# A change to a kernel

A Trainium2 kernel in raw Bass. Each change is traced through the code before it is run; then its result is given, and at the end why.

## The inputs

From the reference program:

~~~python
kernel_name = 'mk_decoder_preln_d2_seqx_r8_9c5384'
~~~

The reference program's inputs, by name, type and shape:

~~~text
x: float32 [16, 56, 256]
ctx_1024: float32 [16, 1500, 128]
L0_attn_Wq: float32 [256, 256]
L0_attn_bq: float32 [256]
L0_attn_Wk: float32 [256, 256]
L0_attn_bk: float32 [256]
L0_attn_Wv: float32 [256, 256]
L0_attn_bv: float32 [256]
L0_attn_Wo: float32 [256, 256]
L0_attn_bo: float32 [256]
L0_attn_alibi_slopes: float32 [16]
L0_xattn_Wq: float32 [256, 2048]
L0_xattn_Wk: float32 [128, 2048]
L0_xattn_Wv: float32 [128, 2048]
L0_xattn_Wo: float32 [2048, 256]
L0_xattn_gq: float32 [128]
L0_xattn_gk: float32 [128]
L0_ffn_factors: float32 [8, 256, 256]
L0_ffn_bias: float32 [256]
L1_attn_W_Q: float32 [256, 256]
L1_attn_W_K: float32 [128, 256]
L1_attn_W_V: float32 [128, 256]
L1_attn_W_O: float32 [256, 256]
L1_xattn_Wq: float32 [256, 256]
L1_xattn_bq: float32 [256]
L1_xattn_Wk: float32 [128, 256]
L1_xattn_bk: float32 [256]
L1_xattn_Wv: float32 [128, 256]
L1_xattn_bv: float32 [256]
L1_xattn_Wkv_dca: float32 [128, 512]
L1_xattn_bkv_dca: float32 [512]
L1_xattn_qn_w: float32 [16]
L1_xattn_qn_b: float32 [16]
L1_xattn_kn_w: float32 [16]
L1_xattn_kn_b: float32 [16]
L1_xattn_kn_dca_w: float32 [16]
L1_xattn_kn_dca_b: float32 [16]
L1_xattn_Wo: float32 [256, 256]
L1_xattn_bo: float32 [256]
L1_ffn_gate_w: float32 [16, 256]
L1_ffn_w1: float32 [16, 64, 256]
L1_ffn_w2: float32 [16, 256, 64]
L1_ffn_w3: float32 [16, 64, 256]
L1_ffn_ws_gate: float32 [256, 256]
L1_ffn_ws_up: float32 [256, 256]
L1_ffn_ws_down: float32 [256, 256]
L1_ffn_shared_gate_w: float32 [1, 256]
~~~

## The kernel

This version passes the check below. Parts that the changes do not touch are left out, as marked.

~~~python
from contextlib import ExitStack
import numpy as np
import concourse.bass as bass
from concourse import mybir
from concourse.alu_op_type import AluOpType as ALU
ACT = mybir.ActivationFunctionType
AX = mybir.AxisListType
F32 = mybir.dt.float32
F32R = mybir.dt.float32r
U32 = mybir.dt.uint32
P = 128
B, S, D = 16, 56, 256
R = 2 * S
NT = B // 2
G = 2
SL = 64
H, HD = 16, 16
HM = 8
KC = D // P
# ... lines 20 to 24 left out
NDCA = 16
XD = 128
E, FI = 16, 64
FA = E * FI + D
EW = FA // FI
CHUNK = 3
CREDIT = 6
ACC = [8, 0, 0] + [8] * (CT - 3)
# ... lines 33 to 43 left out
class Step:
    def __init__(self, sem, n=1):
        self.sem, self.n = sem, n
    def credit(self, eng):
        eng.sem_inc(self.sem, CREDIT * self.n)
    def done(self, index):
        return (index + 1 + CREDIT) * self.n
def wait(eng, step, index):
    eng.wait_ge(step.sem, step.done(index))
# ... lines 53 to 69 left out
def build(nc, a, out):
    ctx = ExitStack()
    with ctx:
# ... lines 73 to 77 left out
        def step(name, n=1):
            s = Step(sem(name), n)
            by_engine[name.split("_")[0]].append(s)
            return s
        PS = ctx.enter_context(nc.psum_tensor("PS", [P, 8, 512], F32))
        x = sb("x", [P, NT, D])
        ident = sb("ident", [P, P])
# ... lines 85 to 91 left out
        eidx = sb("eidx", [P, E])
# ... lines 93 to 106 left out
        lnst = sb("lnst", [P, G, 6])
        lnmv = sb("lnmv", [P, G, 2])
        lnve = sb("lnve", [P, G])
        lnrs = sb("lnrs", [P, G])
        xn = sb("xn", [P, G, D])
        xT = sb("xT", [P, G, KC, R])
# ... lines 113 to 119 left out
        def region(start, size):
            used[start] = 0
            def take(*shape):
                n = int(np.prod(shape))
                at = start + used[start]
# ... lines 125 to 143 left out
        th = take(G, FA)
        hm = take(G, FA)
        hT = take(G, FA // P, R)
        lg = take(G, H + 1)
        le = take(G, H)
        lm = take(G, 1)
        top = take(G, 8)
        topi = sb("topi", [P, G, 8], U32)
        topf = take(G, 8)
        tw = take(G, 4)
        hot = take(G, 2, E)
        comb = take(G, EW)
# ... lines 156 to 158 left out
        w13 = take(KC, 2, FA)
        w2 = take(FA // P, D)
        wr = take(KC, E + 1)
# ... lines 162 to 250 left out
        sp_out = sem("sp_out")
        pool_init = sem("pool_init")
        pe_beat, dve_beat, pool_beat = sem("pe_beat"), sem("dve_beat"), sem("pool_beat")
        dve_setup = sem("dve_setup")
        dve_x = step("dve_x")
        dve_stats, dve_aggr, dve_xn = step("dve_stats"), step("dve_aggr"), step("dve_xn")
        pool_ve, pool_rs = step("pool_ve"), step("pool_rs")
        pe_xT, act_xT = step("pe_xT"), step("act_xT")
        pe_y = step("pe_y")
# ... lines 260 to 293 left out
        act_q1, dve_q1m, dve_kmd = step("act_q1"), step("dve_q1m", 2), step("dve_kmd", 2)
        act_yh, pe_vd, dve_vd = sem("act_yh"), sem("pe_vd"), sem("dve_vd")
        pe_k1, act_k1c, act_k1s, dve_k1ss = step("pe_k1"), step("act_k1c"), step("act_k1s"), step("dve_k1ss")
        pool_k1v, pool_k1r, dve_k1n, pe_k1T, act_k1T = (
            step("pool_k1v"), step("pool_k1r"), step("dve_k1n"), step("pe_k1T"), step("act_k1T"))
        act_v, pe_zs, dve_zr = step("act_v"), step("pe_zs"), step("dve_zr")
        act_scrap = step("act_scrap")
        act_t = step("act_t")
        sp_moe = sem("sp_moe")
# ... lines 303 to 310 stand in the diff
        @block.sync
        def _(sp):
            for s in by_engine["sp"]:
                s.credit(sp)
            sp.dma_start(x[0:R, :, :], a["x"].rearrange("(j r) c -> r j c", r=R)).then_inc(sp_x, 16)
            for dst, name in ((ident, "ident"), (wq0, "wq0"), (wk0, "wk0"), (wv0, "wv0"), (bqk0, "bqk0")):
                sp.dma_start(dst[:], a[name]).then_inc(sp_w0, 16)
            sp.dma_start(bv0, a["bv0"]).then_inc(sp_w0, 16)
            for dst, name in ((hmask, "hmask"), (causal, "causal"), (rel, "rel"), (zsel, "zsel"), (wo0, "wo0"), (cosT, "cosT"), (sinT, "sinT"), (eidx, "eidx")):
                sp.dma_start(dst[:], a[name]).then_inc(sp_w0, 16)
            sp.dma_start(rows[0:P:32, :], a["rows"]).then_inc(sp_w0, 16)
            sp.dma_start(slopes[:, :], a["slopes"].partition_broadcast(P)).then_inc(sp_w0, 16)
            for dst, name in ((wq_x0, "wq_x0"), (wkT_x0, "wkT_x0"), (wvT_x0, "wvT_x0"), (wo_x0, "wo_x0"),
                              (wk_x0, "wk_x0"), (gqk, "gqk"), (lncol, "lncol"), (bvcol, "bvcol")):
                sp.dma_start(dst[:], a[name]).then_inc(sp_wx0, 16)
            def context(X):
                def part(b, c):
                    span = slice(c * CHUNK * CR, (c + 1) * CHUNK * CR)
                    sp.dma_start(cxT[:, span], a["ctxT"][b, :, span]).then_inc(sp_cxT[c].sem, 16)
                def part_rows(b, c):
                    span = slice(c * CHUNK * CR, (c + 1) * CHUNK * CR)
                    sp.dma_start(cxn[0:CR, c * CHUNK:(c + 1) * CHUNK, :],
                                 a["ctx"][b, span, :].rearrange("(t r) c -> r t c", r=CR)).then_inc(sp_cxn[c].sem, 16)
                def parts(b):
                    for c in range(CT // CHUNK):
                        wait(sp, act_chi, (X * B + b - 1) * (CT // CHUNK) + c)
                        wait(sp, dve_clo, (X * B + b - 1) * (CT // CHUNK) + c)
                        part(b, c)
                def parts_rows(b):
                    for c in range(CT // CHUNK):
                        wait(sp, pe_pv, (X * B + b - 1) * CT + CHUNK * c + CHUNK - 1)
# ... lines 342 to 347 left out
                parts(1)
                with loop(sp, 1, B - 1) as b:
                    parts(b + 1)
# ... lines 351 to 354 left out
            wait(sp, pe_qt, 4 * NT - 1)
            context(0)
            wait(sp, dve_ot, B - 1)
            sp.dma_start(factors, a["factors"]).then_inc(sp_fac, 16)
            for dst, name in ((wq_x1, "wq_x1"), (wkv_d, "wkv_d"), (wo_x1, "wo_x1"), (ydT, "ydT"),
                              (wk_x1, "wk_x1"), (wv_x1, "wv_x1")):
                sp.dma_start(dst, a[name]).then_inc(sp_wx1, 16)
            for dst, name in ((bq_x1, "bq_x1"), (bkv_d, "bkv_d"), (bk_x1[:, :], "bk_x1")):
                sp.dma_start(dst, a[name].partition_broadcast(P)).then_inc(sp_wx1, 16)
            for dst, name in ((wq1, "wq1"), (wk1, "wk1"), (wv1, "wv1"), (wo1, "wo1")):
                sp.dma_start(dst, a[name]).then_inc(sp_w1, 16)
            wait(sp, pe_y, NT + 2 * ROWS_AT[3] + 1)
            sp.dma_start(wop_a, a["wop_x1"][:, 0:3]).then_inc(sp_wop, 16)
            sp.wait_ge(act_whi, 4)
            sp.wait_ge(dve_wlo, 2)
            sp.dma_start(wop_x1[3], a["wop_x1"][:, 3]).then_inc(sp_wop, 16)
            wait(sp, dve_x, 5 * NT - 1)
            context(1)
# ... lines 373 to 381 stand in the diff
                s.credit(pe)
            def norm_T(js, L, bank=0):
                for g, j in enumerate(js):
                    wait(pe, dve_xn, L + j)
                    wait(pe, act_xT, L + j - 1)
                    for k in range(KC):
                        ins = pe.transpose(PS[:, bank, k * R:(k + 1) * R], xn[0:R, g, k * P:(k + 1) * P],
                                           ident[0:R, 0:R])
                    ins.then_inc(pe_xT.sem, 1)
            def project(left, right, row, bank, ready=None):
                if row is not None:
                    at = slice(32 * row, 32 * row + 1)
                    pe.matmul(PS[0:R, bank, 0:D], ones[at, 0:R], rows[at, :], start=True, stop=False)
                if ready is not None:
                    wait(pe, *ready)
                for n, (le, ri) in enumerate(zip(left, right)):
                    ins = pe.matmul(PS[0:R, bank, 0:D], le, ri, start=(row is None and n == 0), stop=(n == len(left) - 1))
                ins.then_inc(pe_y.sem, 1)
            def self_scores(js, U, J, ready):
                for g, j in enumerate(js):
# ... lines 402 to 404 left out
                    wait(pe, dve_x, J + j - G)
# ... lines 406 to 451 left out
            def front_0(js):
                norm_T(js, 0)
                for g, j in enumerate(js):
                    wait(pe, act_xT, j)
# ... lines 456 to 468 left out
            def tiles(i, more):
                js = [i * G + g for g in range(G)]
                self_scores(js, 0, 0, [(act_q, 0), (dve_km0, 0)])
                self_values(js, wv0, D)
                if more:
                    front_0([j + G for j in js])
                else:
                    norm_T(range(G), NT)
                self_probabilities_T(js, 0, lambda j: (dve_p, j))
                self_weighted(js, 0)
                context_out(js, 0, SA, wo0, 0)
# ... lines 480 to 644 left out
            def tiles(i, more):
                js = [i * G + g for g in range(G)]
                def between():
                    if more:
                        norm_T([j + G for j in js], NT)
# ... lines 650 to 703 left out
            def front_1(js, first):
                norm_T(js, 2 * NT + 6 if first else 3 * NT)
                L = 2 * NT + 6 if first else 3 * NT
# ... lines 707 to 761 left out
            wait(pe, dve_x, 3 * NT - 1)
            def dca_queries(js):
                norm_T(js, 4 * NT)
                for g, j in enumerate(js):
                    wait(pe, act_xT, 4 * NT + j)
# ... lines 767 to 777 left out
            def tiles(i, more):
                js = [i * G + g for g in range(G)]
                self_scores(js, NT, 3 * NT, [(dve_km1, 0)])
                self_values(js, wv1, P)
                if more:
                    front_1([j + G for j in js], False)
                else:
                    dca_queries(range(G))
                self_probabilities_T(js, NT, lambda j: (act_e, NT + j))
                self_weighted(js, NT)
                context_out(js, NT, SA, wo1, None)
                if not more:
                    dca_queries_T(range(G))
# ... lines 791 to 793 left out
            def tiles(i, more):
                js = [i * G + g for g in range(G)]
                for g, j in enumerate(js):
                    wait(pe, act_q1, j)
                    wait(pe, dve_kmd, j)
                    wait(pe, dve_x, 4 * NT + j - G)
                    for b in range(2):
                        for m in range(KC):
                            at = m * HM * NDCA
                            ins = pe.matmul(PS[SL * b:SL * b + SL, S_BANKS[g][0], at:at + HM * NDCA],
                                            DCA.qT[:, g, m, S * b:S * b + SL], DCA.Km[:, g, b, m], start=True, stop=True,
                                            skip_group_check=True)
# ... lines 806 to 808 left out
                for g, j in enumerate(js):
                    wait(pe, act_e, 2 * NT + j)
                    wait(pe, act_cT, 2 * NT + j - G)
                    for m in range(KC):
                        ins = pe.transpose(PS[:, S_BANKS[g][1], m * P:(m + 1) * P], DCA.Z[:, g, m * P:(m + 1) * P], ident[:, :])
                    ins.then_inc(pe_pTd.sem, 1)
                for g, j in enumerate(js):
                    wait(pe, act_pTd, j)
                    for b in range(2):
                        for m in range(KC):
                            ins = pe.matmul(PS[SL * b:SL * b + SL, S_BANKS[g][0], m * HM * HV:(m + 1) * HM * HV],
                                            DCA.PT[:, g, m, SL * b:SL * b + SL], DCA.va[:, 2 * j + b, m, :],
                                            start=True, stop=True, skip_group_check=True)
# ... lines 822 to 829 left out
            pe.wait_ge(dve_wlo, 3)
            wait(pe, dve_x, 5 * NT - 1)
            pe.wait_ge(pool_init, 19)
            pe.matmul(PS[:, 4, 0:QW], ident[:, :], un, start=True, stop=True)
            cross_attention(1)
            pe.wait_ge(sp_wop, 2 * 16)
            for j in range(NT):
                wait(pe, dve_ot, B + 2 * j + 1)
                wait(pe, dve_x, 5 * NT + j - 2)
# ... lines 839 to 895 stand in the diff
                s.credit(act)
            def norm_T(js, L, to=xT, bank=0):
                for g, j in enumerate(js):
                    wait(act, pe_xT, L + j)
                    act.copy(to[:, g], PS[:, bank, 0:KC * R].rearrange("p (k r) -> p k r", k=KC))\
                       .then_inc(act_xT.sem, 1)
            def self_values(js, U, pairs):
                for g, j in enumerate(js):
                    wait(act, pe_v, U + j)
                    for e in range(2):
                        at = slice(SL * e, SL * e + S)
                        v = PS[at, Q_BANKS[g], 0:2 * pairs * HD].rearrange("p (b a d) -> p b a d", b=2, a=pairs)
                        ins = act.copy(SA.va[at, g, :, 0:pairs, e * HV:e * HV + HD], v)
                    ins.then_inc(act_va.sem, 1)
            def self_exponentials(js, U, scale):
                for g, j in enumerate(js):
                    z = SA.Z[:, g, :, 0:S]
                    wait(act, dve_z, U + j)
                    if U == 0:
                        act.activation(z, z, ACT.Tanh, scale=1.0 / (30.0 * HD ** 0.5)).then_inc(act_tanh.sem, 1)
                        wait(act, act_tanh, j)
                    act.activation(z, z, ACT.Exp, scale=30.0 if U == 0 else scale).then_inc(act_e.sem, 1)
            def self_probabilities_T(js, U):
                for g, j in enumerate(js):
                    for n in range(2):
                        act.wait_ge(pe_pT.sem, pe_pT.done(U + j) - 1 + n)
                        act.copy(SA.PT[:, g, 4 * n:4 * n + 4, :], PS[:, S_BANKS[g][n], :].rearrange("p (h q) -> p h q", h=4))\
                           .then_inc(act_pT.sem, 1)
            def context_out(js, U, V, bias):
                for g, j in enumerate(js):
# ... lines 926 to 931 left out
                    else:
                        act.copy(to, c).then_inc(act_cT.sem, 1)
# ... lines 934 to 940 left out
            def tiles(i, more):
                js = [i * G + g for g in range(G)]
                after = [j + G for j in js]
                self_values(js, 0, PAIRS)
                if more:
                    norm_T(after, 0)
                else:
                    norm_T(range(G), NT)
                self_exponentials(js, 0, None)
                if more:
                    queries_0(after)
                self_probabilities_T(js, 0)
                context_out(js, 0, SA, bv0)
# ... lines 954 to 963 left out
            def squares(b, t, half):
                K = b * CT + t
                for n in (0, 1) if half == 0 else (2, 3):
# ... lines 967 to 971 left out
                    else:
                        wait(act, pool_vek, K - 2)
                        done = b * sum(ACC) + sum(ACC[:t]) + 4 * (n // 2)
# ... lines 975 to 1101 left out
            def tiles(i, more):
                js = [i * G + g for g in range(G)]
                def between():
                    if more:
                        norm_T([j + G for j in js], NT)
                for u in range(4 * G + 2):
                    if u < 4 * G:
                        n, k4 = u % 4, 4 * js[0] + u
                        wait(act, pe_qx, k4)
                        wait(act, dve_ssa, k4 - 4)
                        act.activation(sq_a[0:R, n * 512:(n + 1) * 512], PS[0:R, 1 + n, :], ACT.Square)\
                           .then_inc(act_sqa.sem, 1)
                    if u == 4 * G:
                        between()
                    if u >= 2:
                        n, k4 = (u - 2) % 4, 4 * js[0] + u - 2
                        wait(act, pe_qhT, k4)
                        wait(act, pe_qt, k4 - 4)
                        act.copy(qhT[:, 4 * n:4 * n + 4, :], PS[:, 5 + n % 2, 0:4 * R].rearrange("p (h r) -> p h r", h=4))\
                           .then_inc(act_qhT.sem, 1)
# ... lines 1122 to 1132 left out
            act.copy(y_heads.rearrange("p b (h t) -> p b h t", h=HM),
                     ydT.rearrange("p (b t) -> p b t", b=B).unsqueeze(2).broadcast_to([P, B, HM, NDCA])).then_inc(act_yh, 1)
# ... lines 1135 to 1139 left out
            act.copy(w_hi[:, 0:D], wk_x1).then_inc(act_whi, 1)
            act.wait_ge(dve_setup, 22)
            act.copy(b_hi, bk_x1[0:1, :]).then_inc(act_whi, 1)
            act.copy(ones_r, ones[0:1, :]).then_inc(act_whi, 1)
# ... lines 1144 to 1147 left out
            for n in range(2):
                act.wait_ge(pe_kdT, n + 1)
                act.activation(kTd[:, :, n * P:(n + 1) * P], PS[:, 1, 0:KC * P].rearrange("p (m r) -> p m r", m=KC),
                               ACT.Identity, scale=lncol[:, 4:5], bias=lncol[:, 5:6]).then_inc(act_kd, 1)
# ... lines 1152 to 1158 left out
            def dca_queries_T(js):
                for g, j in enumerate(js):
                    wait(act, pe_q1T, j)
                    wait(act, dve_q1m, j - G)
                    act.activation(DCA.qT[:, g, :, 0:R], PS[:, Q_BANKS[g], 0:KC * R].rearrange("p (m r) -> p m r", m=KC),
                                   ACT.Identity, scale=lncol[:, 0:1], bias=lncol[:, 1:2]).then_inc(act_q1.sem, 1)
            def tiles(i, more):
                js = [i * G + g for g in range(G)]
                self_values(js, NT, PAIRS // 2)
                if more:
                    norm_T([j + G for j in js], 3 * NT)
                else:
                    norm_T(range(G), 4 * NT)
                self_exponentials(js, NT, D ** -0.5)
                if not more:
                    dca_query_squares(range(G))
                self_probabilities_T(js, NT)
                context_out(js, NT, SA, None)
                if not more:
                    dca_queries_T(range(G))
            with loop(act, 0, NT // G - 1) as i:
                tiles(i, True)
            tiles(NT // G - 1, False)
            def tiles(i, more):
                js = [i * G + g for g in range(G)]
                after = [j + G for j in js]
                if more:
                    norm_T(after, 4 * NT)
                for g, j in enumerate(js):
                    wait(act, dve_z, 2 * NT + j)
                    act.activation(DCA.Z[:, g, :], DCA.Z[:, g, :], ACT.Exp, scale=HD ** -0.5).then_inc(act_e.sem, 1)
                for g, j in enumerate(js):
                    wait(act, pe_pTd, j)
                    act.copy(DCA.PT[:, g], PS[:, S_BANKS[g][1], 0:KC * P].rearrange("p (m q) -> p m q", m=KC))\
                       .then_inc(act_pTd.sem, 1)
                if more:
                    dca_query_squares(after)
                context_out(js, 2 * NT, DCA, bvcol)
                if more:
                    dca_queries_T(after)
            with loop(act, 0, NT // G - 1) as i:
                tiles(i, True)
# ... lines 1201 to 1230 stand in the diff
                s.credit(dve)
            def norm(js, L, J):
                for g, j in enumerate(js):
                    if J > 0:
                        wait(dve, dve_x, J - NT + j)
                    dve.bn_stats(lnst[0:R, g, :], x[0:R, j, :]).then_inc(dve_stats.sem, 1)
                for g, j in enumerate(js):
                    wait(dve, dve_stats, L + j)
                    dve.sem_inc(dve_beat, 1)
                    dve.bn_aggr(lnmv[0:R, g, :], lnst[0:R, g, :]).then_inc(dve_aggr.sem, 1)
                for g, j in enumerate(js):
                    wait(dve, pool_rs, L + j)
                    wait(dve, pe_xT, L + j - G)
                    dve.tensor_scalar(xn[0:R, g, :], x[0:R, j, :], lnmv[0:R, g, 0:1], lnrs[0:R, g:g + 1],
                                      ALU.subtract, ALU.mult).then_inc(dve_xn.sem, 1)
            def head_sel(T):
                return hmask[:, :].unsqueeze(2).broadcast_to([P, HM, T])
            def less_largest(js, U, V, banks, largest, z):
                for g, j in enumerate(js):
                    s = banks(g).rearrange("p m (h t) -> p m h t", h=HM)
                    wait(dve, pe_s, U + j)
                    top_of = largest[:, g, :].rearrange("p (m h) -> p m h", m=KC)
                    dve.tensor_reduce(top_of, s, AX.X, ALU.max).then_inc(dve_mx.sem, 1)
                    wait(dve, dve_mx, U - NT + j)
                    dve.tensor_tensor(z(g), s, top_of.unsqueeze(3).broadcast_to([P, KC, HM, V.T]), ALU.subtract)\
                       .then_inc(dve_z.sem, 1)
            def normal_context(js, U, V):
                for g, j in enumerate(js):
                    wait(dve, pe_o, U + j)
                    o = PS[:, S_BANKS[g][0], 0:H * HV].rearrange("p (h d) -> p h d", h=H)
                    dve.reciprocal(V.rc[:, g, :], o[:, :, HD]).then_inc(dve_rc.sem, 1)
                    wait(dve, dve_rc, U + j)
                    if U == NT:
                        dve.tensor_tensor(V.cx[:, g, :].rearrange("p (h m d) -> p m h d", h=HM, m=KC),
                                          o[:, :, 0:HD].rearrange("p (m h) d -> p m h d", m=KC),
                                          V.rc[:, g, :].rearrange("p (m h) -> p m h", m=KC).unsqueeze(3)
                                          .broadcast_to([P, KC, HM, HD]), ALU.mult).then_inc(dve_cx.sem, 1)
# ... lines 1268 to 1273 left out
            def add_rows(js, J, banks=(2, 2)):
                for g, j in enumerate(js):
                    wait(dve, pe_y, J + j)
                    dve.tensor_tensor(x[0:R, j, :], x[0:R, j, :], PS[0:R, banks[g], 0:D], ALU.add).then_inc(dve_x.sem, 1)
# ... lines 1278 to 1281 left out
            dve.tensor_tensor(abias[:, :, :], rel[:, :].unsqueeze(1).broadcast_to([P, H, S]),
                              slopes[:, :].unsqueeze(2).broadcast_to([P, H, S]), ALU.mult).then_inc(dve_setup, 1)
# ... lines 1284 to 1293 left out
            def tiles(i, more):
                js = [i * G + g for g in range(G)]
                after = [j + G for j in js]
                if more:
                    norm(after, 0, 0)
                else:
                    norm(range(G), NT, NT)
                for g, j in enumerate(js):
                    wait(dve, pe_s, j)
                    dve.tensor_tensor(SA.Z[:, g, :, 0:S].rearrange("p (m h) t -> p m h t", m=KC),
                                      self_banks(g).rearrange("p m (h t) -> p m h t", h=HM),
                                      abias[:, :, :].rearrange("p (m h) t -> p m h t", m=KC), ALU.add).then_inc(dve_z.sem, 1)
                for g, j in enumerate(js):
                    wait(dve, act_e, j)
                    z = SA.Z[:, g, :, 0:S]
                    dve.tensor_tensor(z, z, causal[:, :].unsqueeze(1).broadcast_to([P, H, S]), ALU.mult)\
                       .then_inc(dve_p.sem, 1)
                if more:
                    masked_keys_0(after)
                normal_context(js, 0, SA)
                add_rows(js, 0, banks=(3, 6))
# ... lines 1315 to 1485 left out
            def tiles(i, more):
                js = [i * G + g for g in range(G)]
                def between():
                    if more:
                        norm([j + G for j in js], NT, NT)
# ... lines 1491 to 1585 left out
            def rotate(js):
                for g, j in enumerate(js):
# ... lines 1588 to 1596 left out
                    dve.tensor_tensor(SA.qT[:, g, :, 0:R], rope[:, 0], rope[:, 1], ALU.add).then_inc(dve_qk1.sem, 1)
                    dve.tensor_tensor(rope[:, 2, 0], rope[:, 2, 0], rope[:, 2, 1], ALU.add).then_inc(dve_qk1.sem, 1)
                    wait(dve, dve_qk1, j)
                    for b in range(2):
                        dve.tensor_tensor(SA.Km[:, g, b, 0].rearrange("p (h t) -> p h t", h=HM),
                                          rope[:, 2, 0, b * S:(b + 1) * S].unsqueeze(1).broadcast_to([P, HM, S]),
                                          head_sel(S), ALU.mult).then_inc(dve_km1.sem, 1)
# ... lines 1604 to 1606 left out
            def dca_query_sums(js):
                for g, j in enumerate(js):
                    wait(dve, pe_q1, j)
                    dve.tensor_tensor(qs[0:R, g, :], PS[0:R, Q_BANKS[g], 0:D], bq_x1[0:R, :], ALU.add).then_inc(dve_qs.sem, 1)
# ... lines 1611 to 1614 left out
            def dca_normal_queries(js):
                for g, j in enumerate(js):
                    wait(dve, pool_q1r, j)
                    q = qs[0:R, g, :].rearrange("p (h d) -> p h d", h=H)
                    dve.tensor_tensor(q, q, spread(rs1a[0:R, g, :], R, HD), ALU.mult).then_inc(dve_q1n.sem, 1)
# ... lines 1620 to 1627 left out
            def tiles(i, more):
                js = [i * G + g for g in range(G)]
                after = [j + G for j in js]
                if more:
                    wait(dve, dve_x, 3 * NT - 1)
                    norm(after, 3 * NT, 0)
                else:
                    norm(range(G), 4 * NT, 4 * NT)
                less_largest(js, NT, SA, self_banks, SA.mx, lambda g: SA.Z[:, g, :, 0:S].rearrange("p (m h) t -> p m h t", m=KC))
                if more:
                    rotate(after)
                else:
                    dca_query_sums(range(G))
                normal_context(js, NT, SA)
                if not more:
                    dca_normal_queries(range(G))
                    dve.wait_ge(act_kd, 4)
                    dca_masked_keys(range(G))
                add_rows(js, 3 * NT, banks=(3, 6))
# ... lines 1647 to 1649 left out
            def tiles(i, more):
                js = [i * G + g for g in range(G)]
                after = [j + G for j in js]
                if more:
                    norm(after, 4 * NT, 4 * NT)
# ... lines 1655 to 1659 left out
                for g, j in enumerate(js):
                    wait(dve, act_q1, j)
                    for m in range(KC):
                        dve.tensor_tensor(Qall[:, bass.ds(2 * j, 2), m].rearrange("p b (h s) -> p b h s", h=HM),
                                          DCA.qT[:, g, m, 0:R].rearrange("p (b s) -> p b s", b=2).unsqueeze(2)
                                          .broadcast_to([P, 2, HM, S]),
                                          hmask[:, :].unsqueeze(1).unsqueeze(3).broadcast_to([P, 2, HM, S]), ALU.mult)\
                           .then_inc(dve_q1m.sem, 1)
                if more:
                    dca_normal_queries(after)
                    dca_masked_keys(after)
                add_rows(js, 4 * NT, banks=(3, 6))
            with loop(dve, 0, NT // G - 1) as i:
                tiles(i, True)
            tiles(NT // G - 1, False)
            dve.wait_ge(pool_init, 14)
# ... lines 1676 to 1742 stand in the diff
                s.credit(pool)
            pool.memset(nhalf[:, :], -0.5).then_inc(pool_init, 1)
            pool.memset(ones[:, :], 1.0).then_inc(pool_init, 1)
            def clear_self(count):
                pool.memset(SA.qT, 0.0).then_inc(pool_init, 1)
                pool.memset(SA.va, 0.0).then_inc(pool_init, 1)
                pool.memset(SA.Z[:, :, :, S:SL], 0.0).then_inc(pool_init, 1)
                pool.wait_ge(pool_init, count)
                pool.memset(SA.va[0:SL, :, :, :, HD:HV], 1.0).then_inc(pool_init, 1)
# ... lines 1752 to 1755 left out
            def norm(js, L, eps):
                for g, j in enumerate(js):
                    wait(pool, dve_aggr, L + j)
                    pool.sem_inc(pool_beat, 1)
                    pool.tensor_scalar(lnve[0:R, g:g + 1], lnmv[0:R, g, 1:2], eps, None, ALU.add).then_inc(pool_ve.sem, 1)
                    wait(pool, pool_ve, L + j)
                    pool.tensor_tensor(lnrs[0:R, g:g + 1], lnve[0:R, g:g + 1], nhalf[0:R, 0:1], ALU.pow)\
                        .then_inc(pool_rs.sem, 1)
            with loop(pool, 0, NT // G) as i:
                norm([i * G + g for g in range(G)], 0, 1e-5)
            norm(range(G), NT, 1e-5)
            def key_norms(b, t):
# ... lines 1768 to 1771 left out
                pool.sem_inc(pool_beat, 1)
# ... lines 1773 to 1777 left out
            def less_maximum(X, b, t):
# ... lines 1779 to 1788 left out
                pool.tensor_tensor(s, s, Mb[0:n_rows, DIFF[X]:], ALU.subtract).then_inc(pool_d.sem, 1)
            def key_norms_1(b, t):
# ... lines 1791 to 1793 left out
                pool.sem_inc(pool_beat, 1)
# ... lines 1795 to 1809 left out
            def stage_outputs(j):
# ... lines 1811 to 1813 left out
                else:
                    wait(pool, pe_y, NT + 2 * ROWS_AT[j // G - 1] + g)
                pool.sem_inc(pool_beat, 1)
# ... lines 1817 to 1881 left out
def layout(v):
# ... lines 1883 to 1920 left out
    out.update(
# ... lines 1922 to 1925 left out
        w13=np.stack([chunks(np.concatenate([f[e].reshape(E * FI, D), f[w]]).T)
                      for e, w in (("L1_ffn_w1", "L1_ffn_ws_gate"), ("L1_ffn_w3", "L1_ffn_ws_up"))], axis=2),
        w2=chunks(np.concatenate([f["L1_ffn_w2"].transpose(0, 2, 1).reshape(E * FI, D), f["L1_ffn_ws_down"].T])),
        wr=chunks(np.concatenate([f["L1_ffn_gate_w"], f["L1_ffn_shared_gate_w"]]).T),
# ... lines 1930 to 1939 left out
    out.update(
        ident=np.eye(P, dtype=np.float32),
# ... lines 1942 to 1945 left out
        eidx=np.broadcast_to(np.arange(E, dtype=np.float32), (P, E)),
# ... lines 1947 to 1961 left out
~~~

## The check

Each version is built for the chip and then run in the instruction-level simulator with its race detector on. The run must end, and the outputs must be finite and agree with the reference within bounds. A version can fail by a data race, a semaphore race, a deadlock, NaN or inf, wrong values, a read of memory that it has not written, or a refusal by the build. The simulator fills memory that was never written with NaN and refuses most reads of bytes that still belong to an earlier tile.

## Change 1, to the kernel above

~~~diff
--- before.py
+++ after.py
@@ -303,8 +303,8 @@
         pe_lg, dve_lg, dve_lm, dve_le, act_le = step("pe_lg"), step("dve_lg"), step("dve_lm"), step("dve_le"), step("act_le", 2)
         dve_top, dve_topi, dve_topf, dve_tw, dve_hot, dve_comb = (
             step("dve_top"), step("dve_topi"), step("dve_topf"), step("dve_tw", 3), step("dve_hot", 2), step("dve_comb", 2))
-        pe_h, act_th, dve_h, pe_hT, act_hT, dve_hT = (
-            step("pe_h"), step("act_th"), step("dve_h", 3), step("pe_hT"), step("act_hT"), step("dve_hT"))
+        pe_h, act_th, dve_h, pe_hT, act_hT = (
+            step("pe_h", 2), step("act_th"), step("dve_h", 3), step("pe_hT", 3), step("act_hT", 3))
         def loop(eng, start, end):
             return nc.Fori(start, end, 1, engines=bass.OrderedEngineSet([eng.engine]), hint_back_edge=True)
         block = ctx.enter_context(nc.Block())
@@ -373,9 +373,10 @@
             wait(sp, dve_ot, 2 * B - 1)
             for dst, name in ((w13, "w13"), (w2, "w2"), (wr, "wr")):
                 sp.dma_start(dst, a[name]).then_inc(sp_moe, 16)
-            wait(sp, dve_x, 7 * NT - 1)
-            sp.dma_start(out.rearrange("(j r) c -> r j c", r=R), x[0:R, :, :]).then_inc(sp_out, 16)
-            sp.wait_ge(sp_out, 16)
+            for j in range(1, NT, G):
+                wait(sp, dve_x, 6 * NT + j)
+                sp.dma_start(out.rearrange("(j r) c -> r j c", r=R)[:, j - 1:j + 1], x[0:R, j - 1:j + 1, :]).then_inc(sp_out, 16)
+            sp.wait_ge(sp_out, 16 * NT // G)
         @block.tensor
         def _(pe):
             for s in by_engine["pe"]:
@@ -839,57 +840,58 @@
                 project([Qall[:, 2 * j, 0, r * R:(r + 1) * R] for r in range(4)], wop_x1, None, 2 + j % 2)
             pe.wait_ge(sp_moe, 3 * 16)
             wait(pe, dve_x, 6 * NT - 1)
-            def tiles(i, more):
-                js = [i * G + g for g in range(G)]
-                def between():
-                    if more:
-                        norm_T([j + G for j in js], 5 * NT)
-                for g, j in enumerate(js):
-                    wait(pe, act_xT, 5 * NT + j)
-                    wait(pe, dve_lg, j - 1)
-                    wait(pe, dve_hT, i * G - 1)
-                    for k in range(KC):
-                        ins = pe.matmul(PS[0:R, 7, 0:E + 1], xT[:, g, k], wr[:, k, :], start=(k == 0), stop=(k == KC - 1))
-                    ins.then_inc(pe_lg.sem, 1)
-                for g, j in enumerate(js):
-                    wait(pe, dve_x, 6 * NT + i * G - 1)
-                    for w, c, n in ((0, 0, 512), (0, 512, 512), (0, 1024, 256), (1, 0, 256), (1, 256, 512), (1, 768, 512)):
-                        if (w, c) == (0, 0):
-                            pe.wait_ge(dve_h.sem, dve_h.done(j - 1) - 2)
-                        elif (w, c) == (0, 1024):
-                            pe.wait_ge(dve_h.sem, dve_h.done(j - 1) - 1)
+            def expert_norm_T(j):
+                wait(pe, dve_xn, 5 * NT + j)
+                wait(pe, act_xT, 5 * NT + j - 1)
+                wait(pe, act_hT, j - 3)
+                for k in range(KC):
+                    ins = pe.transpose(PS[:, 0, k * R:(k + 1) * R], xn[0:R, j % G, k * P:(k + 1) * P], ident[0:R, 0:R])
+                ins.then_inc(pe_xT.sem, 1)
+            def router(j):
+                wait(pe, act_xT, 5 * NT + j)
+                wait(pe, act_hT, j - 2)
+                for k in range(KC):
+                    ins = pe.matmul(PS[0:R, 7, 0:E + 1], xT[:, j % G, k], wr[:, k, :], start=(k == 0), stop=(k == KC - 1))
+                ins.then_inc(pe_lg.sem, 1)
+            def hidden(j):
+                for w, parts in enumerate((((0, 512), (512, 512), (1024, 256)), ((0, 256), (256, 512), (768, 512)))):
+                    if j:
+                        pe.wait_ge(dve_h.sem, dve_h.done(j - 1) - 2 + w)
+                    for c, n in parts:
                         at = w * FA + c
                         for k in range(KC):
-                            ins = pe.matmul(PS[0:R, 1 + at // 512, at % 512:at % 512 + n], xT[:, g, k],
+                            ins = pe.matmul(PS[0:R, 1 + at // 512, at % 512:at % 512 + n], xT[:, j % G, k],
                                             w13[:, k, w, c:c + n], start=(k == 0), stop=(k == KC - 1),
                                             skip_group_check=True)
                     ins.then_inc(pe_h.sem, 1)
-                for g, j in enumerate(js):
-                    wait(pe, dve_h, j)
-                    for n in range(3):
-                        if n == 0:
-                            wait(pe, act_hT, j * 2 - 1)
-                            wait(pe, act_xT, 5 * NT + i * G + G - 1)
-                        elif n == 1:
-                            wait(pe, dve_hT, j - 1)
-                            wait(pe, dve_lg, i * G + G - 1)
-                        else:
-                            wait(pe, act_hT, j * 2)
-                        for c in range(4 * n, min(4 * n + 4, FA // P)):
-                            ins = pe.transpose(PS[:, 7 if n == 1 else 0, (c % 4) * R:(c % 4 + 1) * R],
-                                               hm[0:R, g, c * P:(c + 1) * P], ident[0:R, 0:R])
-                        ins.then_inc(pe_hT.sem, 1)
-                    if g == G - 1:
-                        wait(pe, act_hT, j * 2 + 1)
-                        between()
-                    wait(pe, act_hT, j * 2 + 1)
-                    wait(pe, dve_hT, j)
-                    wait(pe, dve_x, 6 * NT + j - 1)
-                    project([hT[:, g, c] for c in range(FA // P)], [w2[:, c, :] for c in range(FA // P)], None, 6)
-            norm_T(range(G), 5 * NT)
-            with loop(pe, 0, NT // G - 1) as i:
-                tiles(i, True)
-            tiles(NT // G - 1, False)
+            def hidden_T(j):
+                wait(pe, dve_h, j)
+                for n in range(3):
+                    if n == 0:
+                        wait(pe, act_xT, 5 * NT + min(j + 2, NT - 1))
+                    elif n == 1:
+                        wait(pe, dve_lg, min(j + 1, NT - 1))
+                    else:
+                        pe.wait_ge(act_hT.sem, act_hT.done(j) - 2)
+                    for c in range(4 * n, min(4 * n + 4, FA // P)):
+                        ins = pe.transpose(PS[:, 7 if n == 1 else 0, (c % 4) * R:(c % 4 + 1) * R],
+                                           hm[0:R, j % G, c * P:(c + 1) * P], ident[0:R, 0:R])
+                    ins.then_inc(pe_hT.sem, 1)
+            def experts_out(j):
+                wait(pe, dve_x, 6 * NT + j - 1)
+                wait(pe, act_hT, j)
+                project([hT[:, j % G, c] for c in range(FA // P)], [w2[:, c, :] for c in range(FA // P)], None, 6)
+            expert_norm_T(0)
+            for j in range(NT):
+                router(j)
+                hidden(j)
+                if j + 1 < NT:
+                    expert_norm_T(j + 1)
+                if j:
+                    hidden_T(j - 1)
+                    experts_out(j - 1)
+            hidden_T(NT - 1)
+            experts_out(NT - 1)
         @block.scalar
         def _(act):
             for s in by_engine["act"]:
@@ -1201,30 +1203,29 @@
             tiles(NT // G - 1, False)
             wait(act, dve_x, 5 * NT - 1)
             cross_attention(1)
-            def tiles(i, more):
-                js = [i * G + g for g in range(G)]
-                def between():
-                    if more:
-                        norm_T([j + G for j in js], 5 * NT)
-                for g, j in enumerate(js):
-                    wait(act, dve_le, j)
-                    act.activation(le[0:R, g, :], le[0:R, g, :], ACT.Exp).then_inc(act_le.sem, 1)
-                    act.activation(lg[0:R, g, E:E + 1], lg[0:R, g, E:E + 1], ACT.Tanh, scale=0.5).then_inc(act_le.sem, 1)
-                for g, j in enumerate(js):
-                    wait(act, pe_h, j)
-                    act.activation(th[0:R, g, :], PS[0:R, 1:4, :].rearrange("p a n -> p (a n)")[:, 0:FA], ACT.Tanh,
-                                   scale=0.5).then_inc(act_th.sem, 1)
-                for g, j in enumerate(js):
-                    for n in (0, 2):
-                        wait(act, pe_hT, j * 3 + n)
-                        c = min(4, FA // P - 4 * n)
-                        act.copy(hT[:, g, 4 * n:4 * n + c, :], PS[:, 0, 0:c * R].rearrange("p (c r) -> p c r", c=c))\
-                           .then_inc(act_hT.sem, 1)
-                between()
-            norm_T(range(G), 5 * NT)
-            with loop(act, 0, NT // G - 1) as i:
-                tiles(i, True)
-            tiles(NT // G - 1, False)
+            def expert_norm_T(j):
+                wait(act, pe_xT, 5 * NT + j)
+                act.copy(xT[:, j % G], PS[:, 0, 0:KC * R].rearrange("p (k r) -> p k r", k=KC)).then_inc(act_xT.sem, 1)
+            def hidden_T(j):
+                for n in range(3):
+                    act.wait_ge(pe_hT.sem, pe_hT.done(j) - 2 + n)
+                    c = min(4, FA // P - 4 * n)
+                    act.copy(hT[:, j % G, 4 * n:4 * n + c, :],
+                             PS[:, 7 if n == 1 else 0, 0:c * R].rearrange("p (c r) -> p c r", c=c)).then_inc(act_hT.sem, 1)
+            expert_norm_T(0)
+            for j in range(NT):
+                g = j % G
+                wait(act, dve_le, j)
+                act.activation(le[0:R, g, :], le[0:R, g, :], ACT.Exp).then_inc(act_le.sem, 1)
+                act.activation(lg[0:R, g, E:E + 1], lg[0:R, g, E:E + 1], ACT.Tanh, scale=0.5).then_inc(act_le.sem, 1)
+                act.wait_ge(pe_h.sem, pe_h.done(j) - 1)
+                act.activation(th[0:R, g, :], PS[0:R, 1:4, :].rearrange("p a n -> p (a n)")[:, 0:FA], ACT.Tanh,
+                               scale=0.5).then_inc(act_th.sem, 1)
+                if j + 1 < NT:
+                    expert_norm_T(j + 1)
+                if j:
+                    hidden_T(j - 1)
+            hidden_T(NT - 1)
         @block.vector
         def _(dve):
             for s in by_engine["dve"]:
@@ -1676,67 +1677,75 @@
             cross_attention(1)
             with loop(dve, 0, NT // G) as i:
                 add_rows([i * G + g for g in range(G)], 5 * NT, banks=(2, 3))
-            def tiles(i, more):
-                js = [i * G + g for g in range(G)]
-                def between():
-                    if more:
-                        norm([j + G for j in js], 5 * NT, 6 * NT)
-                for g, j in enumerate(js):
-                    wait(dve, pe_lg, j)
-                    dve.tensor_copy(lg[0:R, g, :], PS[0:R, 7, 0:E + 1]).then_inc(dve_lg.sem, 1)
-                for g, j in enumerate(js):
-                    wait(dve, dve_lg, j)
-                    dve.tensor_reduce(lm[0:R, g, :], lg[0:R, g, 0:E], AX.X, ALU.max).then_inc(dve_lm.sem, 1)
-                for g, j in enumerate(js):
-                    wait(dve, dve_lm, j)
-                    dve.tensor_scalar(le[0:R, g, :], lg[0:R, g, 0:E], lm[0:R, g, :], None, ALU.subtract)\
-                       .then_inc(dve_le.sem, 1)
-                for g, j in enumerate(js):
-                    wait(dve, act_le, j)
-                    dve.sem_inc(dve_beat, 1)
-                    dve.max(top[0:R, g, :], le[0:R, g, :]).then_inc(dve_top.sem, 1)
-                    wait(dve, dve_top, j)
-                    dve.sem_inc(dve_beat, 1)
-                    dve.max_index(topi[0:R, g, :], top[0:R, g, :], le[0:R, g, :]).then_inc(dve_topi.sem, 1)
-                    wait(dve, dve_topi, j)
-                    dve.tensor_copy(topf[0:R, g, :], topi[0:R, g, :]).then_inc(dve_topf.sem, 1)
-                    dve.tensor_tensor(tw[0:R, g, 0:1], top[0:R, g, 0:1], top[0:R, g, 1:2], ALU.add).then_inc(dve_tw.sem, 1)
-                    dve.wait_ge(dve_tw.sem, dve_tw.done(j) - 2)
-                    dve.reciprocal(tw[0:R, g, 1:2], tw[0:R, g, 0:1]).then_inc(dve_tw.sem, 1)
-                    dve.wait_ge(dve_tw.sem, dve_tw.done(j) - 1)
-                    dve.tensor_scalar(tw[0:R, g, 2:4], top[0:R, g, 0:2], tw[0:R, g, 1:2], 0.5, ALU.mult, ALU.mult)\
-                       .then_inc(dve_tw.sem, 1)
-                    wait(dve, dve_tw, j)
-                    wait(dve, dve_topf, j)
-                    for n in range(2):
-                        dve.tensor_scalar(hot[0:R, g, n, :], eidx[0:R, :], topf[0:R, g, n:n + 1], tw[0:R, g, 2 + n:3 + n],
-                                          ALU.is_equal, ALU.mult).then_inc(dve_hot.sem, 1)
-                    wait(dve, dve_hot, j)
-                    dve.tensor_tensor(comb[0:R, g, 0:E], hot[0:R, g, 0, :], hot[0:R, g, 1, :], ALU.add).then_inc(dve_comb.sem, 1)
-                    dve.tensor_scalar(comb[0:R, g, E:EW], lg[0:R, g, E:E + 1].broadcast_to([R, EW - E]), 1.0, 0.25,
-                                      ALU.add, ALU.mult).then_inc(dve_comb.sem, 1)
-                for g, j in enumerate(js):
-                    wait(dve, act_th, j)
-                    wait(dve, pe_h, j)
-                    flat_h = hm[0:R, g, :]
-                    h1, h3 = (PS[0:R, 1:6, :].rearrange("p a n -> p (a n)")[:, c:c + FA] for c in (0, FA))
-                    dve.scalar_tensor_tensor(flat_h, th[0:R, g, :], 1.0, h1, ALU.add, ALU.mult).then_inc(dve_h.sem, 1)
-                    dve.wait_ge(dve_h.sem, dve_h.done(j) - 2)
-                    dve.tensor_tensor(flat_h, flat_h, h3, ALU.mult).then_inc(dve_h.sem, 1)
-                    dve.wait_ge(dve_h.sem, dve_h.done(j) - 1)
-                    wait(dve, dve_comb, j)
-                    blocks = flat_h.rearrange("p (e i) -> p e i", i=FI)
-                    dve.tensor_tensor(blocks, blocks, comb[0:R, g, :].unsqueeze(2).broadcast_to([R, EW, FI]), ALU.mult)\
-                       .then_inc(dve_h.sem, 1)
-                    if g == G - 1:
-                        between()
-                    wait(dve, pe_hT, j * 3 + 1)
-                    dve.tensor_copy(hT[:, g, 4:8, :], PS[:, 7, 0:4 * R].rearrange("p (c r) -> p c r", c=4)).then_inc(dve_hT.sem, 1)
-                add_rows(js, 6 * NT, banks=(6, 6))
-            norm(range(G), 5 * NT, 6 * NT)
-            with loop(dve, 0, NT // G - 1) as i:
-                tiles(i, True)
-            tiles(NT // G - 1, False)
+            def expert_norm(j):
+                g = j % G
+                wait(dve, dve_x, 5 * NT + j)
+                dve.bn_stats(lnst[0:R, g, :], x[0:R, j, :]).then_inc(dve_stats.sem, 1)
+                wait(dve, dve_stats, 5 * NT + j)
+                dve.bn_aggr(lnmv[0:R, g, :], lnst[0:R, g, :]).then_inc(dve_aggr.sem, 1)
+                wait(dve, pool_rs, 5 * NT + j)
+                wait(dve, pe_xT, 5 * NT + j - G)
+                dve.tensor_scalar(xn[0:R, g, :], x[0:R, j, :], lnmv[0:R, g, 0:1], lnrs[0:R, g:g + 1],
+                                  ALU.subtract, ALU.mult).then_inc(dve_xn.sem, 1)
+            def router(j):
+                g = j % G
+                wait(dve, pe_lg, j)
+                dve.tensor_copy(lg[0:R, g, :], PS[0:R, 7, 0:E + 1]).then_inc(dve_lg.sem, 1)
+                wait(dve, dve_lg, j)
+                dve.tensor_reduce(lm[0:R, g, :], lg[0:R, g, 0:E], AX.X, ALU.max).then_inc(dve_lm.sem, 1)
+                wait(dve, dve_lm, j)
+                dve.tensor_scalar(le[0:R, g, :], lg[0:R, g, 0:E], lm[0:R, g, :], None, ALU.subtract)\
+                   .then_inc(dve_le.sem, 1)
+            def combine(j):
+                g = j % G
+                wait(dve, act_le, j)
+                dve.max(top[0:R, g, :], le[0:R, g, :]).then_inc(dve_top.sem, 1)
+                wait(dve, dve_top, j)
+                dve.max_index(topi[0:R, g, :], top[0:R, g, :], le[0:R, g, :]).then_inc(dve_topi.sem, 1)
+                wait(dve, dve_topi, j)
+                dve.tensor_copy(topf[0:R, g, :], topi[0:R, g, :]).then_inc(dve_topf.sem, 1)
+                dve.tensor_tensor(tw[0:R, g, 0:1], top[0:R, g, 0:1], top[0:R, g, 1:2], ALU.add).then_inc(dve_tw.sem, 1)
+                dve.wait_ge(dve_tw.sem, dve_tw.done(j) - 2)
+                dve.reciprocal(tw[0:R, g, 1:2], tw[0:R, g, 0:1]).then_inc(dve_tw.sem, 1)
+                dve.wait_ge(dve_tw.sem, dve_tw.done(j) - 1)
+                dve.tensor_scalar(tw[0:R, g, 2:4], top[0:R, g, 0:2], tw[0:R, g, 1:2], 0.5, ALU.mult, ALU.mult)\
+                   .then_inc(dve_tw.sem, 1)
+                wait(dve, dve_tw, j)
+                wait(dve, dve_topf, j)
+                for n in range(2):
+                    dve.tensor_scalar(hot[0:R, g, n, :], eidx[0:R, :], topf[0:R, g, n:n + 1], tw[0:R, g, 2 + n:3 + n],
+                                      ALU.is_equal, ALU.mult).then_inc(dve_hot.sem, 1)
+                wait(dve, dve_hot, j)
+                dve.tensor_tensor(comb[0:R, g, 0:E], hot[0:R, g, 0, :], hot[0:R, g, 1, :], ALU.add).then_inc(dve_comb.sem, 1)
+                dve.tensor_scalar(comb[0:R, g, E:EW], lg[0:R, g, E:E + 1].broadcast_to([R, EW - E]), 1.0, 0.25,
+                                  ALU.add, ALU.mult).then_inc(dve_comb.sem, 1)
+            def hidden(j):
+                g = j % G
+                wait(dve, act_th, j)
+                flat_h = hm[0:R, g, :]
+                h1, h3 = (PS[0:R, 1:6, :].rearrange("p a n -> p (a n)")[:, c:c + FA] for c in (0, FA))
+                dve.scalar_tensor_tensor(flat_h, th[0:R, g, :], 1.0, h1, ALU.add, ALU.mult).then_inc(dve_h.sem, 1)
+                dve.wait_ge(dve_h.sem, dve_h.done(j) - 2)
+                wait(dve, pe_h, j)
+                dve.tensor_tensor(flat_h, flat_h, h3, ALU.mult).then_inc(dve_h.sem, 1)
+                dve.wait_ge(dve_h.sem, dve_h.done(j) - 1)
+                wait(dve, dve_comb, j)
+                blocks = flat_h.rearrange("p (e i) -> p e i", i=FI)
+                dve.tensor_tensor(blocks, blocks, comb[0:R, g, :].unsqueeze(2).broadcast_to([R, EW, FI]), ALU.mult)\
+                   .then_inc(dve_h.sem, 1)
+            def expert_added(j):
+                wait(dve, pe_y, 6 * NT + j)
+                dve.tensor_tensor(x[0:R, j, :], x[0:R, j, :], PS[0:R, 6, 0:D], ALU.add).then_inc(dve_x.sem, 1)
+            expert_norm(0)
+            for j in range(NT):
+                router(j)
+                if j + 1 < NT:
+                    expert_norm(j + 1)
+                combine(j)
+                hidden(j)
+                if j:
+                    expert_added(j - 1)
+            expert_added(NT - 1)
         @block.gpsimd
         def _(pool):
             for s in by_engine["pool"]:
~~~

### Trace

1. Hunks in order.
 - Steps: `pe_h` becomes 2 per tile, `pe_hT` and `act_hT` 3 per tile, and `dve_hT` goes.
 - sync: one output DMA becomes four, over `x[0:R, j-1:j+1]`, on `sp_out`.
 - PE: the MoE loop is unrolled and skewed by one tile. It touches banks 0 (norm and hT), 7 (router and hT part 1), 1 to 5 (hidden) and 6 (output).
 - ACT: the same skew. All three `hT` copies are now on ACT, and `th` starts at `pe_h.done(j) - 1`.
 - DVE: `expert_norm`, `router`, `combine`, `hidden`, `expert_added` per tile. The `dve_beat` increments in this part go, and `wait(dve, pe_h, j)` moves behind the first product.

2. Counts. `done(index) = (index + 7) * n`, with a credit of 6n.
 - `act_hT` starts at 18. `wait(pe, act_hT, j - 3)` at j=0 asks for 12, and `router(0)` asks for 15; both are met.
 - `pe_h` starts at 12 and becomes 14 after tile 0. `pe_h.done(0) - 1` = 13 is the first half of tile 0.
 - `pe_hT.done(j) - 2 + n` at j=0 is 19, 20, 21, for three increments. These counts agree.

3. Output. `range(1, 8, 2)` gives j = 1, 3, 5, 7, so four DMAs and 64 in total; `16 * NT // G` is 64. Each waits for `dve_x` at `6 * NT + j`, whose increments come in tile order from `expert_added`. Later adds write other j slices. The single `sp_out` is waited only at the full sum, so partial completions from several DMAs cannot meet it early. Closed.

4. Bank 0. `expert_norm_T(j+1)` waits for `act_hT` of j-2, so the last hidden copy out of bank 0 is over. `hidden_T(j-1)` n=0 waits for `act_xT` at `5*NT + min(j+1, 7)`, which is the norm copy. n=2 waits for `act_hT.done - 2`, the n=0 copy. Closed at j=1 and 4 alike.

5. Bank 7. `router(j)` overwrites it: was the logit copy of j-1 finished? For j≥2, `hidden_T(j-2)` has already waited for `dve_lg` at j-1. For j=1 no `hidden_T` has run. But `act_xT` at 5NT+1 comes from `dve_xn` at 5NT+1, and DVE issues that after `wait(dve, dve_lg, 0)` in `router(0)`. The ACT copy of j-2 is covered by `wait(pe, act_hT, j - 2)`. Closed.

6. Banks 1 to 5. With FA = 1280, w=0 covers flat columns 0 to 1279: bank 1, bank 2 and bank 3 columns 0 to 255. w=1 covers 1280 to 2559: bank 3 columns 256 to 511, bank 4 and bank 5. Bank 3 is shared by the two halves, on the same partitions 0 to 111.

7. ACT at tile 0. PE executes the w=0 parts, the last matmul raises `pe_h` to 13, and PE goes on at once to w=1 part `(0, 256)`: at = 1280, `1 + at // 512` = 3, columns 256 to 511. ACT has `act.wait_ge(pe_h.sem, pe_h.done(j) - 1)`, 13, and then reads `PS[0:R, 1:4, :]` flattened to 0:1280, which ends in bank 3 columns 0 to 255. Is there anything between the PE write and this read? The removed line waited for `pe_h` of j as a whole. In the new code, for j=0 there is no wait at all in front of w=1; for j≥1 it is `dve_h.done(j-1) - 1`, about the previous tile. Nothing orders the `th` activation of tile j against the w=1 write of tile j. Bytes are disjoint, but the bank and quadrants are the same. The Trainium skill's PSUM page says that two engines on one bank × quadrant at once raise `PSUM_COLLISION`, disjoint columns included.

8. DVE, first product. `scalar_tensor_tensor(flat_h, th, 1.0, h1, ...)` waits only for `act_th` at j, which itself depends on the first half. `wait(dve, pe_h, j)` comes after it. So the bank 3 part of `h1` is also read with no order against the w=1 matmuls into bank 3.

9. Next tile. The removed code had a separate wait for `(0, 1024)`: `dve_h.done(j - 1) - 1`. Now w=0 has only `done(j - 1) - 2`, the first product. Tile 1: `dve_h` starts at 18, the first product of tile 0 makes it 19, and done(0) - 2 = 19. PE then writes 0:512, 512:1024 and 1024:1280, the last in bank 3. Meanwhile DVE runs `flat_h * h3`, where `h3` begins at bank 3 column 256. Could an earlier wait cover it? `router(1)` needs `act_xT` of 5NT+1, and its `dve_xn` is issued before `hidden(0)` on DVE; `act_hT` at -1 is credit. Neither reaches the second product. For j=4 the added waits include `dve_h` at 2 and `dve_lg` at 3 (from `hidden_T(2)`) and `dve_x` at 6NT+1 (from `experts_out(2)`), all before tile 3's h3 read. Also unordered.

10. Do the engines meet in time? For step 7, ACT reads 1280 columns after the increment, bank 3 last, while PE enters bank 3 directly. The instructions overlap for certain in span; whether both touch bank 3 in one cycle depends on speed. For step 9, PE fills banks 1 and 2 before bank 3, while DVE starts its read in bank 3. An order-based detector reports either without needing the cycle.

11. SBUF reuse.
 - `hm` slot g: `hidden(j)` on DVE follows `act_th` j, then PE's `hidden(j)`, which stands after `hidden_T(j-2)`; PE matmuls complete in order. Closed.
 - `xT` slot: ACT writes j+1 after `pe_xT` j+1, which is behind `hidden(j-1)`. Closed.
 - `hT` slot: the ACT copy for j follows `pe_hT` j, and `experts_out(j-2)` stands before that. Closed.
 - `lnrs` slot: pool at j waits for `dve_aggr` j, which DVE issues after `pe_lg` j-1, itself dependent on `xn` j-1, which DVE issues after `xn` j-2. Closed.
 - `th`: ACT at j needs `pe_h` j, and PE waited for the first product of j-1. Closed.

12. Deadlock. For j=1: PE `router(1)` needs `xn(1)`, which DVE issues after `router(0)`. `hidden(1)` needs DVE `hidden(0)`, which needs `act_le` 0, `act_th` 0 and `pe_h` 0, all available. `expert_norm_T(2)` needs `xn(2)`, issued before DVE `hidden(1)`. `expert_added(0)` needs `experts_out(0)`, which needs ACT `hidden_T(0)` after `th(1)`. No cycle. Pool's lines for this norm are left out, so whether they match the aggregate counts is not shown, though the count per tile is unchanged.

13. Weighing. Bank 3 straddles the two halves, and the new half-tile waits leave three unordered cross-engine pairs: PE w=1 against the ACT `th` read and the DVE first product, and PE w=0 of the next tile against the `h3` read. The earliest is at tile 0, PE against ACT. The forecast is a PSUM bank conflict, reported as a data race; the remaining doubt is whether disjoint columns in one bank are reported.

Verdict before the run: it fails with a data race (chance of passing: 12 in 100).

### Result

The version failed with a data race.

~~~text
PsumBankConflict: PSUM bank conflict (core 0): Activation READ(PS) and the earlier PE WRITE(PS) both use PSUM bank 3, partitions 0-31, and nothing orders them: the earlier instruction is PE instruction #10683 and engine Activation is only synchronized with PE instructions through #10681.
Prior Instruction I-5041 :  PE Matmult out=[dt.float32@PS_set+1792:[[4096, 112], [1, 256]]] in=[dt.float32@big_set+18176:[[33244, 128], [1, 256]], dt.float32@xT_set+112:[[448, 128], [1, 112]]] start_tensor_calc=False stop_tensor_calc=True tile_size=(128, 128) tile_position=(0, 0) 
Current Instruction I-9391 : ACT Activation wait:S[pe_h]>=13 out=[dt.float32@big_set:[[33244, 112], [1, 1280]]] in=[dt.float32@PS_set+512:[[4096, 112], [1, 1280]], 0, 0.5, 0] func=ActivationFunctionType.Tanh  update:S[act_th]++1
~~~

## Trying a fix

Step 7 found it: the Activation's `wait:S[pe_h]>=13` reaches PE #10681, while #10683, at PS+1792, writes bank 3 columns 256 to 511. Steps 8 and 9 name its siblings. The halves must meet at a bank boundary, and bank 3 must await the second product.

~~~diff
--- before.py
+++ after.py
@@ -855,8 +855,8 @@
                 ins.then_inc(pe_lg.sem, 1)
             def hidden(j):
-                for w, parts in enumerate((((0, 512), (512, 512), (1024, 256)), ((0, 256), (256, 512), (768, 512)))):
-                    if j:
-                        pe.wait_ge(dve_h.sem, dve_h.done(j - 1) - 2 + w)
-                    for c, n in parts:
+                for parts in (((0, 0, 512), (0, 512, 512), (0, 1024, 256), (1, 0, 256)), ((1, 256, 512), (1, 768, 512))):
+                    for w, c, n in parts:
+                        if j and w == 0 and c != 512:
+                            pe.wait_ge(dve_h.sem, dve_h.done(j - 1) - (1 if c else 2))
                         at = w * FA + c
                         for k in range(KC):
~~~

The first `pe_h` increment now follows every bank 3 write, so ACT and the first product read banks 1 to 3 while PE fills only 4 and 5. The next tile enters bank 3 after the `h3` read. `pe_h` still rises twice per tile, and no wait looks forward. The removed `dve_beat` increments and the left-out pool lines may hide a second fault; that is the main doubt. Chance of passing: 85 in 100.

The patched version passed the check.

The run confirms the cure in the simulator, not on a chip. Bank 3 now lies wholly in the first half, which orders the reads of steps 7 and 8; the wait in front of `(0, 1024)` orders the read of step 9. Given up: the Tanh waits for one w=1 part more, and the next tile's w=0 part at column 1024 again waits for the second product, as before the change. The doubt about `dve_beat` and the left-out pool lines met no fault.

## Why change 1 failed

The deciding rule is in the message and the Trainium skill's PSUM page: a bank × quadrant needs order between two engines even when the columns are disjoint. Before the change the Tanh's `wait(act, pe_h, j)` covered all six parts, and `dve_h.done(j - 1) - 1` stood in front of `(0, 1024)`.

On a chip the fault shows when the two accesses meet in bank 3: that page gives `PSUM_COLLISION` and mostly wrong data for colliding readers. Whether they meet here was not tried on a chip.

The trace in hindsight. The forecast was right: the run failed on the pair of step 7.

Step 10 is false at "The instructions overlap for certain in span": ACT first waits for `wait(act, dve_le, j)`, so PE may have finished w=1 by then. The true fact is only that no order exists.

The pairs of steps 8 and 9 follow from the printed lines, though no message names them; the patched version orders both.

The result settles step 13's doubt about disjoint columns in one bank. Step 12 left the pool count open, as its lines are left out; the patched version's run ended without a deadlock.

To carry over. When one completion wait is split into halves of a PSUM result, compute which banks each half occupies: if a half ends mid-bank and the next starts there, a reader on another engine, released by the first half, has no order against the writer of the second in that bank and quadrant unless another wait gives it. The same goes for the next tile's writer when it is let into a bank before the last read there.
